# A change to a kernel

A Trainium2 kernel in Tile for eight cores. Each change is traced through the code before it is run; then its result is given, and at the end why.

## The inputs

From the reference program:

~~~python
kernel_name = 'mk_conv_attn_hybrid_d2_conv_nhwc96_acec33'
~~~

The reference program's inputs, by name, type and shape, before any split over the cores:

~~~text
x: bfloat16 [8, 64, 64, 96]
L0_conv_in_proj_w: bfloat16 [384, 96]
L0_conv_conv_w: bfloat16 [192, 1, 3, 3]
L0_conv_conv_b: bfloat16 [192]
L0_conv_x_proj_w: bfloat16 [4, 38, 192]
L0_conv_dt_proj_w: bfloat16 [4, 192, 6]
L0_conv_dt_proj_b: bfloat16 [4, 192]
L0_conv_A_logs: bfloat16 [768, 16]
L0_conv_Ds: bfloat16 [768]
L0_conv_ln_g: bfloat16 [192]
L0_conv_ln_b: bfloat16 [192]
L0_conv_out_proj_w: bfloat16 [96, 192]
L1_attn_Wqkv: bfloat16 [96, 288]
L1_attn_bqkv: bfloat16 [288]
L1_attn_Wff: bfloat16 [96, 96]
L1_attn_bff: bfloat16 [96]
L1_ffn_W1: bfloat16 [384, 96]
L1_ffn_b1: bfloat16 [384]
L1_ffn_W2: bfloat16 [96, 384]
L1_ffn_b2: bfloat16 [96]
~~~

## The kernel

This version passes the check below. Parts that the changes do not touch are left out, as marked.

~~~python
import concourse.bass as bass
from concourse import mybir
from concourse.masks import make_identity
BF = mybir.dt.bfloat16
F16 = mybir.dt.float16
F32 = mybir.dt.float32
U16 = mybir.dt.uint16
ACT = mybir.ActivationFunctionType
OP = mybir.AluOpType
AX = mybir.AxisListType
PSUM = bass.MemoryType.PSUM
DRAM = bass.MemoryType.DRAM
L = 4096
HL = 2048
D = 192
def input_shard_spec():
    return {"x": (("core_a", "core_b", "hbm"), None, None, None)}
def bc(ap, shape):
    return ap.to_broadcast(shape)
def kernel(tc, ins, outs):
    nc = tc.nc
    x_d = ins["x"][0].rearrange("h w c -> (h w) c")
    out_d = outs[0]
    from contextlib import ExitStack
    with ExitStack() as top:
        cst = top.enter_context(tc.tile_pool(name="cst", bufs=1))
        drm = top.enter_context(tc.tile_pool(name="drm", bufs=1, space=DRAM))
        main_stack = top.enter_context(ExitStack())
        identf = cst.tile([128, 128], F32, name="identf")
        make_identity(nc, identf[:])
        ident = cst.tile([128, 128], BF, name="ident")
        nc.vector.tensor_copy(ident[:], identf[:])
        sel = cst.tile([128, 16, 8, 16], BF, name="sel")
        nc.gpsimd.tensor_copy(
            sel[:], bc(ident[:].rearrange("p (g j) -> p g j", g=16).unsqueeze(3), [128, 16, 8, 16]))
        self_f = cst.tile([128, 8], F32, name="self_f")
        nc.vector.tensor_reduce(self_f[:], identf[:].rearrange("p (j n) -> p j n", n=16), axis=AX.X, op=OP.add)
        selY = cst.tile([128, 8], BF, name="selY")
        nc.vector.tensor_copy(selY[:], self_f[:])
        eighth = cst.tile([128, 128], BF, name="eighth")
        nc.vector.memset(eighth[:], 0.125)
        mhalf = cst.tile([128, 32], F32, name="mhalf")
        nc.vector.memset(mhalf[:], -0.5)
        acol = cst.tile([128, 96], F32, name="acol")
        alog = cst.tile([128, 96], BF, name="alog")
        dtb = cst.tile([128, 6], F32, name="dtb")
        wbcA = cst.tile([128, 2, 64], BF, name="wbcA")
        wbcB = cst.tile([128, 2, 64], BF, name="wbcB")
        wdA = cst.tile([128, 4, 128], BF, name="wdA")
        wdB = cst.tile([128, 4, 128], BF, name="wdB")
        wdA2 = cst.tile([128, 2, 128], BF, name="wdA2")
        wdB2 = cst.tile([128, 2, 128], BF, name="wdB2")
        for t in (wbcB, wdB, wdB2):
            nc.gpsimd.memset(t[:], 0.0)
        diagA = cst.tile([128, 128], BF, name="diagA")
        diagB = cst.tile([128, 64], BF, name="diagB")
        def quant(v):
            u = v.bitcast(U16)
            nc.vector.tensor_scalar(out=u, in0=u, scalar1=3221225472.0, scalar2=3221225472.0, op0=OP.add,
                                    op1=OP.subtract)
        idh = cst.tile([128, 128], F16, name="idh")
        nc.gpsimd.tensor_copy(idh[:], identf[:])
        wo1 = cst.tile([128, 96], BF, name="wo1")
        wo2 = cst.tile([128, 96], BF, name="wo2")
        nc.gpsimd.memset(wo2[:], 0.0)
        lgf = cst.tile([128, 4], F32, name="lgf")
        wq = cst.tile([97, 288], BF, name="wq")
        wff = cst.tile([96, 96], BF, name="wff")
        bff = cst.tile([1, 96], BF, name="bff")
        wqTb = cst.tile([96, 97], BF, name="wqTb")
        maskb = cst.tile([96, 96], BF, name="maskb")
        w1T = cst.tile([96, 384], F16, name="w1T")
        w2T = cst.tile([128, 3, 96], F16, name="w2T")
        b1q = cst.tile([128, 3], F32, name="b1q")
        b2q = cst.tile([128, 96], F16, name="b2q")
        wzT = cst.tile([96, 192], BF, name="wzT")
        y13D = drm.tile([L, D], BF, name="y13D")
        bcD = [drm.tile([64, L], BF, name=f"bcD{p}") for p in range(2)]
        xnD = drm.tile([96, L], BF, name="xnD")
        duD = [[drm.tile([128, L], BF, name=f"duD{p}{t}") for t in range(3)] for p in range(2)]
        big = main_stack.enter_context(tc.tile_pool(name="big", bufs=1))
        X13A = big.tile([128, 2, HL], BF, name="X13A", tag="xb0")
        X13B = big.tile([128, 2, HL], BF, name="X13B", tag="xb1")
        X02A = big.tile([128, 2, HL], BF, name="X02A")
        X02B = big.tile([128, 2, HL], BF, name="X02B")
        with tc.tile_pool(name="pro", bufs=1) as pro, tc.tile_pool(name="pps", bufs=1, space=PSUM) as pps:
            wzero = pro.tile([128, 512], BF, name="wzero")
            nc.vector.memset(wzero[:], 0.0)
            def warm(n):
                wp_ = pps.tile([128, 512], F32, name="warm", tag="cv", bufs=4)
                for _ in range(n):
                    nc.tensor.matmul(wp_[:], wzero[:, 0:128], wzero[:], start=True, stop=True)
            xl = pro.tile([128, 4, 8, 96], BF, name="xl")
# ... lines 94 to 96 left out
            winA = pro.tile([128, 96], BF, name="winA")
            winB = pro.tile([128, 96], BF, name="winB")
            wz1 = pro.tile([128, 96], BF, name="wz1")
            wz2 = pro.tile([64, 96], BF, name="wz2")
# ... lines 101 to 107 left out
            cwA = pro.tile([128, 9], BF, name="cwA")
            cwB = pro.tile([128, 9], BF, name="cwB")
# ... lines 110 to 113 left out
            cb16 = pro.tile([128, 2], BF, name="cb16")
# ... lines 115 to 117 left out
            cbf = pro.tile([128, 2], F32, name="cbf")
            nc.vector.tensor_copy(cbf[:], cb16[:])
            def prep_tail_weights():
                wo = pro.tile([96, D], BF, name="wo")
                nc.gpsimd.dma_start(out=wo[:], in_=ins["L0_conv_out_proj_w"][:, :])
                lgb = pro.tile([128, 4], BF, name="lgb")
# ... lines 124 to 128 left out
                p = pps.tile([128, 2, 96], BF, name="wtp", tag="tp", bufs=2)
# ... lines 130 to 137 left out
                qtp = pps.tile([96, 97], BF, name="qtp", tag="tp", bufs=2)
                nc.tensor.transpose(qtp[:], wq[:, 0:96], ident[0:97, 0:97])
                nc.vector.tensor_copy(wqTb[:], qtp[:])
                e6 = pro.tile([6, 6, 16], F32, name="e6")
                nc.vector.tensor_copy(e6[:], bc(identf[0:6, 0:6].unsqueeze(2), [6, 6, 16]))
                mkp = pps.tile([96, 96], F32, name="mkp", tag="tp", bufs=2)
# ... lines 144 to 146 left out
                w1 = pro.tile([128, 3, 96], BF, name="w1")
                nc.gpsimd.dma_start(out=w1[:], in_=ins["L1_ffn_W1"].rearrange("(a p) c -> p a c", p=128))
                w2 = pro.tile([96, 384], BF, name="w2")
                nc.gpsimd.dma_start(out=w2[:], in_=ins["L1_ffn_W2"][:, :])
                b1 = pro.tile([128, 3], BF, name="b1")
                nc.gpsimd.dma_start(out=b1[:], in_=ins["L1_ffn_b1"].rearrange("(a p) -> p a", p=128))
                b2 = pro.tile([128, 96], BF, name="b2")
                nc.gpsimd.dma_start(out=b2[:], in_=ins["L1_ffn_b2"].rearrange("(o d) -> o d", o=1).to_broadcast([128, 96]))
                b1h = pro.tile([128, 3], F16, name="b1h")
# ... lines 156 to 160 left out
                for a in range(3):
                    p = pps.tile([96, 128], BF, name="w1p", tag="tp", bufs=2)
                    nc.tensor.transpose(p[:], w1[:, a, :], ident[:])
                    nc.vector.tensor_copy(w1T[:, 128 * a:128 * a + 128], p[:])
                    p = pps.tile([128, 96], BF, name="w2p", tag="tp", bufs=2)
# ... lines 166 to 170 left out
            wt = pro.tile([96, 18, 128], BF, name="wt")
            for t, (w_, c_) in enumerate(((winA, cwA), (winB, cwB))):
                sc = pro.tile([128, 9, 96], BF, name="sc", tag="sc", bufs=2)
                nc.vector.tensor_tensor(out=sc[:], in0=bc(w_[:].unsqueeze(1), [128, 9, 96]),
                                        in1=bc(c_[:].unsqueeze(2), [128, 9, 96]), op=OP.mult)
                for q in range(3):
                    wp = pps.tile([96, 3, 128], BF, name="wp", tag="tp", bufs=2)
# ... lines 178 to 180 left out
            xp = pro.tile([96, 66, 66], BF, name="xp")
# ... lines 182 to 184 left out
            for q in range(4):
                for jg in range(2):
                    tp = pps.tile([96, 4, 128], BF, name="tp", tag="tp", bufs=2)
                    for j in range(4):
                        nc.tensor.transpose(tp[:, j, :], xl[:, q, 4 * jg + j, :], ident[:])
                    nc.scalar.copy(xpv[:, q, 4 * jg:4 * jg + 4], tp[:].rearrange("c j (h w) -> c j h w", w=8))
            warm(8)
            st = pro.tile([96, 8, 6], F32, name="st")
            for i in range(8):
                nc.vector.bn_stats(st[:, i, :], xp[:, 1 + 8 * i:9 + 8 * i, 1:65])
            mv = pro.tile([96, 2], F32, name="mv")
            nc.vector.bn_aggr(mv[:], st[:].rearrange("p a b -> p (a b)"))
            ms = pro.tile([96, 2], F32, name="ms")
# ... lines 198 to 200 left out
            e3 = pro.tile([32, 32, 3], F32, name="e3")
            nc.vector.tensor_copy(e3[:], bc(identf[0:32, 0:32].unsqueeze(2), [32, 32, 3]))
            gmp = pps.tile([96, 96], F32, name="gmp", tag="tp", bufs=2)
            e3f = e3[:].rearrange("p a b -> p (a b)")
            nc.tensor.matmul(gmp[:], e3f, e3f, start=True, stop=True)
            gm = pro.tile([96, 96], F32, name="gm")
            nc.vector.tensor_copy(gm[:], gmp[:])
            gsp = pps.tile([96, 2], F32, name="gsp", tag="tp", bufs=2)
            nc.tensor.matmul(gsp[:], gm[:], ms[:], start=True, stop=True)
            gs = pro.tile([96, 2], F32, name="gs")
            nc.vector.tensor_scalar(out=gs[:], in0=gsp[:], scalar1=1.0 / 3.0, scalar2=None, op0=OP.mult)
            warm(8)
            gv = pro.tile([96, 4], F32, name="gv")
# ... lines 214 to 220 left out
            zp = pps.tile([96, 192], BF, name="zp", tag="tp", bufs=2)
# ... lines 222 to 224 left out
            xn = pro.tile([96, 4, 8, 128], BF, name="xn")
# ... lines 226 to 229 left out
            def prep_scalars():
                al = pro.tile([96, 128], BF, name="al")
                nc.sync.dma_start(out=al[:], in_=ins["L0_conv_A_logs"].rearrange("(q j) n -> q (j n)", j=8))
                alp = pps.tile([128, 96], BF, name="alp", tag="tp", bufs=2)
# ... lines 234 to 236 left out
                dt16 = pro.tile([128, 6], BF, name="dt16")
# ... lines 238 to 243 left out
                ds16 = pro.tile([128, 8], BF, name="ds16")
# ... lines 245 to 247 left out
                dsum = pro.tile([128, 2], F32, name="dsum")
# ... lines 249 to 251 left out
            def prep_proj():
                rd = pro.tile([38, 4, 192], BF, name="rd")
                nc.gpsimd.memset(rd[:], 0.0)
                dtl = pro.tile([128, 4, 6], BF, name="dtl")
                dtl2 = pro.tile([64, 4, 6], BF, name="dtl2")
# ... lines 257 to 259 left out
                for k in range(4):
                    dp = pps.tile([6, 192], BF, name="dp", tag="tp", bufs=2)
# ... lines 262 to 264 left out
                xpw = pro.tile([38, 4, 256], BF, name="xpw")
# ... lines 266 to 268 left out
                for k in range(4):
                    ph, hi = (0, k // 2) if k % 2 == 1 else (1, k // 2)
                    for t in range(2):
                        wx = pps.tile([128, 224], F32, name="wx", tag="tp", bufs=2)
# ... lines 273 to 276 left out
                        if t == 0:
                            nc.vector.tensor_copy(wbcA[:, ph, 32 * hi:32 * hi + 32], wx[:, 0:32])
                            nc.scalar.copy(wdA[:, k, :], wx[:, 32:160])
                            nc.vector.tensor_copy(wdA2[:, ph, 64 * hi:64 * hi + 64], wx[:, 160:224])
                        else:
                            r = slice(64 * ph, 64 * ph + 64)
                            nc.vector.tensor_copy(wbcB[r, ph, 32 * hi:32 * hi + 32], wx[r, 0:32])
                            nc.scalar.copy(wdB[r, k, :], wx[r, 32:160])
                            nc.vector.tensor_copy(wdB2[r, ph, 64 * hi:64 * hi + 64], wx[r, 160:224])
            for hb in range(8):
# ... lines 287 to 291 left out
                for t, (xo, xs) in enumerate(((X02A, X13A), (X02B, X13B))):
                    cp = pps.tile([128, 512], F32, name="cp", tag="cv", bufs=4)
# ... lines 294 to 296 left out
                                         xp[:, 8 * hb + dy:8 * hb + dy + 8, dx:dx + 64],
                                         start=(tap == 0), stop=(tap == 8))
                    nc.scalar.activation(xo[:, :, 256 * hb:256 * hb + 256].rearrange("p e i -> p i e"),
                                         cp[:].rearrange("p (i e) -> p i e", e=2), ACT.Silu, bias=cbf[:, t:t + 1])
                    for e in range(2):
                        nc.vector.tensor_copy(
                            xs[:].rearrange("p f (v g t) -> p t f v g", g=2, t=32)[:, 4 * hb:4 * hb + 4, :, :, e],
                            xo[:, e, 256 * hb:256 * hb + 256].rearrange("p (q f v) -> p q f v", q=4, f=2))
        ws = top.enter_context(ExitStack())
        wk = ws.enter_context(tc.tile_pool(name="wk", bufs=1, reuse_waits="tile"))
        mps = ws.enter_context(tc.tile_pool(name="mps", bufs=1, space=PSUM, reuse_waits="tile"))
        def prep_a():
            nc.scalar.activation(acol[:], alog[:], ACT.Exp)
            nc.vector.tensor_scalar(out=acol[:], in0=acol[:], scalar1=-1.0, scalar2=None, op0=OP.mult)
        KS = ((1, 3), (0, 2))
        state = [dict(B=[None, None], C=[None, None], D=[None] * 3, T=[None, None]) for _ in range(2)]
        XS = ((X13A, X13B), (X02A, X02B))
        SLOT = {(0, "B", 0): "B0", (0, "B", 1): "B1", (0, "C", 0): "C0", (0, "C", 1): "C1",
                (1, "B", 0): "xb0", (1, "B", 1): "xb1", (1, "C", 0): "T0", (1, "C", 1): "C0",
                (0, "D", 0): "Dl0", (0, "D", 1): "Dl1", (0, "D", 2): "Dl2",
                (1, "D", 0): "Dl0", (1, "D", 1): "Dl1", (1, "D", 2): "B1",
                (0, "T", 0): "T0", (0, "T", 1): "T1", (1, "T", 0): "B0", (1, "T", 1): "T1"}
        def flat(t):
            return t[:].rearrange("p e i -> p (e i)")
        def array(ph, kind, i):
            if state[ph][kind][i] is None:
                state[ph][kind][i] = big.tile([128, L], BF, name=f"{kind}{ph}{i}", tag=SLOT[ph, kind, i])
            return state[ph][kind][i]
        def task_bc(ph, e, hh, eng, tag="tmp"):
            XAf, XBf = flat(XS[ph][0]), flat(XS[ph][1])
            c0 = HL * e + 1024 * hh
            hold = []
            def one():
                rp = mps.tile([128, 1024], F32, name="rp", tag="rep", bufs=2)
                for c in range(2):
                    q = slice(c0 + 512 * c, c0 + 512 * c + 512)
                    o = rp[0:64, 512 * c:512 * c + 512]
                    nc.tensor.matmul(o, wbcA[:, ph, :], XAf[:, q], start=True, stop=False)
                    nc.tensor.matmul(o, wbcB[:, ph, :], XBf[:, q], start=False, stop=True)
                t = wk.tile([128, 1024], BF, name="bct", tag=tag, bufs=2 if tag == "tmp" else 4)
                (nc.vector.tensor_copy if eng == "dve" else nc.scalar.copy)(t[0:64, :], rp[0:64, :])
                hold.append(t)
            def two():
                nc.sync.dma_start(out=bcD[ph][:, 2048 * hh + 1024 * e:2048 * hh + 1024 * e + 1024], in_=hold[0][0:64, :])
            return one, two
        def load_bc(ph, kind, i, e, hh):
            r0 = 32 * i + 16 * "BC".index(kind)
            c0 = HL * e + 1024 * hh
            dst = array(ph, kind, i)
            src = bcD[ph][r0:r0 + 16, 2048 * hh + 1024 * e:2048 * hh + 1024 * e + 1024]
            nc.sync.dma_start(out=dst[:, c0:c0 + 1024], in_=bc(src.unsqueeze(0), [8, 16, 1024]))
        def task_d(ph, t, e, hh, eng, tag="tmp"):
            XAf, XBf = flat(XS[ph][0]), flat(XS[ph][1])
            dl = array(ph, "D", t)
            if t < 2:
                k = KS[ph][t]
                w1, w2, bcol = wdA[:, k, :], wdB[:, k, :], k
            else:
                w1, w2, bcol = wdA2[:, ph, :], wdB2[:, ph, :], 4 + ph
            c0 = HL * e + 1024 * hh
            s = slice(c0, c0 + 1024)
            hold = []
            def one():
                rp = mps.tile([128, 1024], F32, name="rp", tag="rep", bufs=2)
                for c in range(2):
                    q = slice(c0 + 512 * c, c0 + 512 * c + 512)
                    o = rp[:, 512 * c:512 * c + 512]
                    nc.tensor.matmul(o, w1, XAf[:, q], start=True, stop=False)
                    nc.tensor.matmul(o, w2, XBf[:, q], start=False, stop=True)
                nc.scalar.activation(dl[:, s], rp[:], ACT.Softplus, bias=dtb[:, bcol:bcol + 1])
            def two():
                du = wk.tile([128, 1024], BF, name="dut", tag=tag, bufs=2 if tag == "tmp" else 4)
                eng.tensor_tensor(out=du[:], in0=dl[:, s], in1=(XAf if t < 2 else XBf)[:, s], op=OP.mult)
                hold.append(du)
            def three():
                nc.sync.dma_start(out=duD[ph][t][:, 2048 * hh + 1024 * e:2048 * hh + 1024 * e + 1024], in_=hold[0][:])
            return one, two, three
        def task_t(ph, which, e, c, eng):
            t = e if which == 0 else 2
            s = slice(HL * e + 512 * c, HL * e + 512 * c + 512)
            hold = []
            def one():
                tmp = wk.tile([128, 2, 512], BF, name="tt", tag="tmp", bufs=2)
                p0 = 2048 * (c // 2) + 1024 * e + 512 * (c % 2)
                nc.sync.dma_start(out=tmp[:, 0, :], in_=duD[ph][t][:, p0:p0 + 512])
                eng.tensor_tensor(out=tmp[:, 1, :], in0=state[ph]["B"][e][:, s], in1=state[ph]["C"][e][:, s], op=OP.mult)
                hold.append(tmp)
            def two():
                tmp = hold[0]
                dst = array(ph, "T", which)
                ps = mps.tile([128, 1024], F32, name="rp", tag="rep", bufs=2)
                nc.tensor.matmul(ps[:, 0:512], eighth[:], tmp[:, 1, :], start=True, stop=True)
                hold.extend((dst, ps))
            def three():
                tmp, dst, ps = hold
                nc.vector.tensor_tensor(out=dst[:, s], in0=ps[:, 0:512], in1=tmp[:, 0, :], op=OP.mult)
            return one, two, three
        ysbs = [big.tile([128, 32, D], BF, name="ysb13", tag="ysb"), None]
        y13h = [None, None]
        zT = [None, None]
        late = {}
        halves = []
        for ph in range(2):
            for gp in range(12):
                for d in range(2):
                    for gi in range(2):
                        for n_ in range(2):
                            halves.append(dict(ph=ph, g=2 * gp + gi, d=d, n=n_, hh=n_ if d == 0 else 1 - n_))
        N = len(halves)
        NP = N // 2
        def rep_exp(u, es, dst):
            g, d, o = u["g"], u["d"], 1024 * u["hh"]
            k = KS[u["ph"]][d]
            t, r = (d, g) if g < 16 else (2, (g - 16) + 8 * d)
            lhs = sel[:, r].rearrange("p j n -> p (j n)")
            Dv = state[u["ph"]]["D"][t][:].rearrange("p (e i) -> p e i", e=2)
            rp = mps.tile([128, 1024], F32, name="rp", tag="rep", bufs=2)
            for c in range(2):
                for q, e in enumerate(es):
                    nc.tensor.matmul(rp[:, 512 * c:512 * c + 512], lhs, Dv[:, e, o + 512 * c:o + 512 * c + 512],
                                     start=(q == 0), stop=(q == len(es) - 1))
            nc.scalar.activation(dst[:], rp[:], ACT.Exp, scale=acol[:, k * 24 + g:k * 24 + g + 1])
        def stage_du(h):
            u = halves[h]
            g, o = u["g"], 1024 * u["hh"]
            t = u["d"] if g < 16 else 2
            r = g if g < 16 else (g - 16) + 8 * u["d"]
            u["du"] = wk.tile([128, 2, 1024], BF, name="du", tag="du", bufs=3)
            nc.sync.dma_start(out=u["du"][:].rearrange("p e i -> p (e i)"),
                              in_=bc(duD[u["ph"]][t][8 * r:8 * r + 8, 2 * o:2 * o + 2048].unsqueeze(1), [8, 16, 2048]))
        def stage_a(h):
            u = halves[h]
            ph, g, d, hh = u["ph"], u["g"], u["d"], u["hh"]
            S = state[ph]
            o = 1024 * hh
            if "du" not in u:
                stage_du(h)
            du = u["du"]
            b = wk.tile([128, 2, 1024], BF, name="b", tag="b", bufs=4)
            Bv = S["B"][d][:].rearrange("p (e i) -> p e i", e=2)
            (nc.vector if h < 3 else nc.gpsimd).tensor_tensor(out=b[:], in0=du[:], in1=Bv[:, :, o:o + 1024], op=OP.mult)
            u["b"] = b
        def stage_as(h):
            u = halves[h]
            u["as_"] = wk.tile([128, 1024], BF, name="as_", tag="as", bufs=4)
            rep_exp(u, (1 - u["d"],), u["as_"])
        def stage_P(h):
            u = halves[h]
            u["P"] = wk.tile([128, 1024], BF, name="P", tag="P", bufs=4)
            rep_exp(u, (0, 1), u["P"])
        def stage_af(h):
            u = halves[h]
            u["af"] = wk.tile([128, 1024], BF, name="af", tag="af", bufs=4)
            rep_exp(u, (u["d"],), u["af"])
        def stage_m2(h):
            u = halves[h]
            m2 = wk.tile([128, 1024], BF, name="m2", tag="m2", bufs=2)
            nc.vector.tensor_tensor(out=m2[:], in0=u["as_"][:], in1=u["b"][:, u["d"]], op=OP.mult)
            u["m2"] = m2
        def stage_s(h):
            u = halves[h]
            sp = mps.tile([128, 1024], F32, name="sp", tag="sp", bufs=1)
            for c in range(2):
                q = slice(512 * c, 512 * c + 512)
                nc.tensor.matmul(sp[:, q], ident[:], u["b"][:, 1 - u["d"], q], start=True, stop=False)
                nc.tensor.matmul(sp[:, q], ident[:], u["m2"][:, q], start=False, stop=True)
            u["sp"] = sp
        def stage_scan(h):
            u = halves[h]
            d = u["d"]
            s = 1 - d
            X = u["X"] = wk.tile([128, 2, 1026], BF, name="X", tag="X", bufs=2)
            z = 0 if d == 0 else 1024
            if u["n"] == 0:
                nc.vector.memset(X[:, s, z:z + 1], 0.0)
                init = 0.0
            else:
                v = halves[h - 1]["X"]
                init = v[:, s, 1024 - z:1025 - z]
            u["init"] = init
            P, sp = u["P"], u["sp"]
            xo = X[:, s, 1 - d:1025 - d]
            if d == 0:
                nc.vector.tensor_tensor_scan(xo, P[:], sp[:], init, OP.mult, OP.add)
            else:
                nc.vector.tensor_tensor_scan(xo[:, ::-1], P[:, ::-1], sp[:, ::-1], init, OP.mult, OP.add)
        def stage_carry(h):
            u = halves[h]
            if u["n"]:
                s, z = 1 - u["d"], 1024 * u["d"]
                nc.scalar.copy(u["X"][:, s, z:z + 1], u["init"])
        cur = {}
        def stage_c(h):
            u = halves[h]
            f, X = u["d"], u["X"]
            nc.vector.tensor_tensor(out=X[:, f, 1 - f:1025 - f], in0=u["af"][:], in1=X[:, 1 - f, f:f + 1024], op=OP.mult)
        def stage_c2(h):
            u = halves[h]
            d, X, o = u["d"], u["X"], 1024 * u["hh"]
            hC = wk.tile([128, 2, 1024], BF, name="hC", tag="hC", bufs=2)
            Cv = state[u["ph"]]["C"][d][:].rearrange("p (e i) -> p e i", e=2)
            nc.vector.tensor_tensor(out=hC[:], in0=X[:, :, 1 - d:1025 - d], in1=Cv[:, :, o:o + 1024], op=OP.mult)
            u["hC"] = hC
        def rows(o, q, r):
            a = o + 512 * q + r
            return slice(a, a + 509, 4)
        def stage_y(h):
            u = halves[h]
            ph, g, d, hh, hC = u["ph"], u["g"], u["d"], u["hh"], u["hC"]
            S = state[ph]
            gi = g % 2
            if gi == 0 and d == 0 and u["n"] == 0:
                cur["yps"] = mps.tile([128, 2, 32, 8], F32, name="yps", tag="yps", bufs=2)
                cur["first"] = True
            yps = cur["yps"]
            for q in range(2):
                for r in range(4):
                    for e in range(2):
                        nc.tensor.matmul(yps[:, gi, 16 * hh + 8 * q + 2 * r + e, :], hC[:, e, rows(0, q, r)], selY[:],
                                         start=cur["first"], stop=False, skip_group_check=True)
                        cur["first"] = False
            last = d == 1 and u["n"] == 1 and gi == 1
            k = 4 * d + 2 * gi + u["n"]
            if g < 2:
                todo = [(a, b) for a in (g - 1, g) for b in range(32)] if last else []
            else:
                todo = [(g - gi + k // 4, b) for b in range(8 * (k % 4), 8 * (k % 4) + 8)]
            T = S["T"]
            for gg, j in todo:
                hq, q, r, e = j // 16, j // 8 % 2, j // 2 % 4, j % 2
                if g < 16:
                    tt, rt = T[0], ident[:, 8 * gg:8 * gg + 8]
                else:
                    c0 = 8 * (gg - 16) + 64 * e
                    tt, rt = T[1], ident[:, c0:c0 + 8]
                end = last and (gg, j) == todo[-1] and ph == 0
                nc.tensor.matmul(yps[:, gg % 2, j, :], tt[:, rows(HL * e + 1024 * hq, q, r)], rt, start=False,
                                 stop=end, skip_group_check=True)
                if ph == 1:
                    if g < 16:
                        xt, rt = X02A, diagA[:, 8 * gg:8 * gg + 8]
                    else:
                        xt, rt = X02B, diagB[:, 8 * (gg - 16):8 * (gg - 16) + 8]
                    nc.tensor.matmul(yps[:, gg % 2, j, :], xt[:, e, rows(1024 * hq, q, r)], rt, start=False,
                                     stop=False, skip_group_check=True)
            if last and ph == 1 and g == 1:
                late["finish"] = lambda: finish(ph, g, yps)
            elif last:
                finish(ph, g, yps)
        def finish(ph, g, yps):
            if True:
                if ph == 1:
                    for i in range(2):
                        nc.tensor.matmul(yps[:, :, 16 * i:16 * i + 16, :], ident[:],
                                         y13h[i][:, :, 8 * g - 8:8 * g + 8].rearrange("p j (g d) -> p g j d", g=2),
                                         start=False, stop=i == 1, skip_group_check=True)
                if ph == 1 and g == 1:
                    ysbs[1] = big.tile([128, 32, D], BF, name="ysb02", tag="ysb")
                nc.scalar.copy(ysbs[ph][:, :, 8 * g - 8:8 * g + 8].rearrange("p j (g d) -> p g j d", g=2), yps[:])
                if ph == 0 and g == 23:
                    nc.sync.dma_start(out=y13D[:].rearrange("(q p j) d -> p q (j d)", q=4, p=128),
                                      in_=ysbs[0][:].rearrange("p (q j) d -> p q (j d)", q=4))
        def load_y13(i, q, wh):
            if q == 0 and wh == 0:
                y13h[i] = big.tile([128, 16, D], BF, name=f"y13h{i}", tag=("C1", "Dl2")[i])
            yv = y13D[:].rearrange("(w j q h) d -> w q h j d", w=8, j=8, q=4)
            for w in range(4 * wh, 4 * wh + 4):
                nc.sync.dma_start(out=y13h[i][w:w + 121:8, 8 * q:8 * q + 8, :], in_=yv[w, 2 * i + q])
        def task_z(q):
            hold = []
            def one():
                if q == 0:
                    zT[0] = big.tile([128, L], BF, name="zTA", tag="Dl0")
                    zT[1] = big.tile([128, L], BF, name="zTB", tag="Dl1")
                xc = wk.tile([96, 1024], BF, name="xc", tag="tmp", bufs=2)
                nc.sync.dma_start(out=xc[:], in_=xnD[:, 1024 * q:1024 * q + 1024])
                hold.append(xc)
            def two():
                for zt, a in ((zT[0], 0), (zT[1], 64)):
                    rp = mps.tile([128, 1024], F32, name="rp", tag="rep", bufs=2)
                    for c in range(2):
                        nc.tensor.matmul(rp[:, 512 * c:512 * c + 512], wzT[:, a:a + 128],
                                         hold[0][:, 512 * c:512 * c + 512], start=True, stop=True)
                    nc.scalar.activation(zt[:, 1024 * q:1024 * q + 1024], rp[:], ACT.Silu)
            return one, two
        def load_x():
            late["x"] = big.tile([128, 4, 768], BF, name="xres", tag="B0")
            nc.sync.dma_start(out=late["x"][:], in_=x_d.rearrange("(q p j) c -> p q (j c)", q=4, p=128))
        plan, front = {}, {}
        def at(h, *fns):
            plan.setdefault(h, []).extend(fns)
        def pt(fn, *a):
            return lambda: fn(*a)
        def staged(h, gaps, fns):
            for fn, gap in zip(fns, gaps):
                if gap:
                    front.setdefault(h + gap, []).append(fn)
                else:
                    at(h, fn)
        order = ((0, 0), (1, 0), (0, 1), (1, 1))
        rorder = ((0, 1), (1, 1), (0, 0), (1, 0))
        pool, dve = nc.gpsimd, nc.vector
        def now(fns):
            for fn in fns:
                fn()
        for k in (0, 2):
            for e, hh in order[k:k + 2]:
                now(task_bc(0, e, hh, "dve", "P"))
            for e, hh in order[k:k + 2]:
                now(task_d(0, 0, e, hh, dve, "af"))
            for e, hh in order[k:k + 2]:
                load_bc(0, "B", 0, e, hh)
            stage_du(k // 2)
        for e, hh in rorder:
            now(task_d(0, 1, e, hh, dve, "P"))
        for e, hh in order[:2]:
            load_bc(0, "C", 0, e, hh)
        prep_a()
        for i, (e, hh) in enumerate(rorder):
            if i < 2:
                at(-2, pt(load_bc, 0, "C", 0, *order[2 + i]))
            at(-2 + i // 2, pt(load_bc, 0, "B", 1, e, hh))
            at(i // 2, pt(load_bc, 0, "C", 1, e, hh))
            staged(i, (0, 1, 1), task_t(0, 0, 0, i, dve))
            staged(min(4 + i, 6), (0, 1, 1), task_t(0, 0, 1, i, dve))
        for i, (e, hh) in enumerate(order):
            staged(12 + 4 * i, (0, 1, 2), task_d(0, 2, e, hh, pool))
        for i in range(8):
            staged(30 + 2 * i, (0, 1, 1), task_t(0, 1, i // 4, i % 4, pool))
        for i, (e, hh) in enumerate(order):
            staged(48 + 3 * i, (0, 1), task_bc(1, e, hh, "act"))
            at(60, pt(load_bc, 1, "B", 0, e, hh))
            at(61, pt(load_bc, 1, "B", 1, e, hh))
            at(67, pt(load_bc, 1, "C", 0, e, hh))
            staged(65 + 3 * i, (0, 1, 2), task_d(1, 0, e, hh, pool))
            staged(77 + 3 * i, (0, 1, 2), task_d(1, 1, *rorder[i], pool))
            at(NP - 3, pt(load_bc, 1, "C", 1, *rorder[i]))
            staged(NP - 6 + i, (0, 1, 1), task_t(1, 0, 0, i, pool))
            staged(NP + 1 + i, (0, 1, 1), task_t(1, 0, 1, i, pool))
            staged(NP + 14 + 4 * i, (0, 1, 2), task_d(1, 2, e, hh, pool))
            staged(NP + 68 + 4 * i, (0, 2), task_z(i))
        for i in range(8):
            staged(NP + 32 + 2 * i, (0, 1, 1), task_t(1, 1, i // 4, i % 4, pool))
            at(NP + 3 + i, pt(load_y13, i // 4, i // 2 % 2, i % 2))
        at(NP + 12, lambda: late["finish"]())
        at(NP + 67, load_x)
        ET = mybir.EngineType
        with tc.manual_schedule(engines={ET.PE, ET.Activation, ET.DVE, ET.Pool, ET.SP}):
            for h in range(-5, N + 2):
                if 0 <= h - 2 < N:
                    stage_y(h - 2)
                if 0 <= h < N:
                    stage_scan(h)
                if 0 <= h + 3 < N:
                    stage_P(h + 3)
                if 0 <= h + 1 < N:
                    stage_s(h + 1)
                if 0 <= h < N:
                    stage_carry(h)
                for fn in front.pop(h, []) + plan.pop(h, []):
                    fn()
                if h + 4 < N and h + 4 >= 0:
                    stage_a(h + 4)
                if 0 <= h + 2 < N:
                    stage_af(h + 2)
                if 0 <= h + 5 < N:
                    stage_as(h + 5)
                if 0 <= h - 1 < N:
                    stage_c(h - 1)
                if 0 <= h + 2 < N:
                    stage_m2(h + 2)
                if 0 <= h - 1 < N:
                    stage_c2(h - 1)
        assert not plan and not front
        ws.close()
        tl = top.enter_context(tc.tile_pool(name="tl", bufs=1, reuse_waits="tile"))
        tps = top.enter_context(tc.tile_pool(name="tps", bufs=1, space=PSUM, reuse_waits="tile"))
        J = 32
        y = ysbs[1]
        zTA, zTB, xres = zT[0], zT[1], late["x"]
        wqf = tl.tile([97, 288], F32, name="wqf")
        nc.gpsimd.tensor_copy(wqf[:], wq[:])
        wfff = tl.tile([96, 96], F32, name="wfff")
        nc.gpsimd.tensor_copy(wfff[:], wff[:])
        bfff = tl.tile([1, 96], F32, name="bfff")
        nc.gpsimd.tensor_copy(bfff[:], bff[:])
        wqT = tl.tile([96, 97], F32, name="wqT")
        nc.gpsimd.tensor_copy(wqT[:], wqTb[:])
        elast = tl.tile([1, 97], F32, name="elast")
        nc.gpsimd.memset(elast[:, 0:96], 0.0)
        nc.gpsimd.memset(elast[:, 96:97], 1.0)
        yn = tl.tile([128, J, D], BF, name="yn")
        t1h = [big.tile([128, 16, 96], F32, name=f"t1{i}", tag=("Dl2", "B1")[i]) for i in range(2)]
        def t1(j, n=4):
            return t1h[j // 16][:, j % 16:j % 16 + n, :]
        ygA = big.tile([128, J, 128], BF, name="ygA", tag="C0")
        ygB = big.tile([128, J, 128], BF, name="ygB", tag="C1")
        tn = big.tile([128, J, 98], F16, name="tn", tag="xb0")
        nc.gpsimd.memset(tn[:, :, 96:98], 1.0)
        tnT = big.tile([97, J, 128], F16, name="tnT", tag="xb1")
        x2 = big.tile([128, J, 96], F16, name="x2", tag="X02A")
        xqT = big.tile([96, J, 128], F16, name="xqT", tag="X02B")
        res = big.tile([128, 4, 768], BF, name="res", tag="T0")
        every = [tl.tile([128, 8, 768], BF, name=f"every{q}") for q in range(4)]
        def warm(n):
            p = tps.tile([128, 512], F32, name="warm", tag="warm")
            for _ in range(n):
                nc.tensor.matmul(p[:], ident[:], zTA[:, 0:512], start=True, stop=True)
        class Norm:
            def __init__(self, nm, n, eps):
                self.n, self.eps = n, eps
                self.st = tl.tile([128, J, 6], F32, name=nm + "st", tag="lnst", bufs=2)
                self.mu, self.rs, self.nb, self.df = (tl.tile([128, J], F32, name=nm + s, tag="ln" + s, bufs=2)
                                                      for s in ("mu", "rs", "nb", "df"))
            def bn(self, src, j0, n):
                for j in range(j0, j0 + n):
                    nc.vector.bn_stats(self.st[:, j, :], src(j))
            def math(self, q):
                st = self.st
                s = slice(8 * q, 8 * q + 8)
                mu, rs, df = self.mu[:, s], self.rs[:, s], self.df[:, s]
                nc.vector.tensor_tensor(out=df, in0=st[:, s, 1], in1=st[:, s, 4], op=OP.subtract)
                nc.vector.tensor_tensor(out=rs, in0=st[:, s, 2], in1=st[:, s, 5], op=OP.add)
                nc.vector.tensor_tensor(out=df, in0=df, in1=df, op=OP.mult)
                nc.vector.scalar_tensor_tensor(out=rs, in0=rs, scalar=4.0 / self.n, in1=df, op0=OP.mult, op1=OP.add)
                nc.vector.tensor_scalar(out=rs, in0=rs, scalar1=0.25, scalar2=self.eps, op0=OP.mult, op1=OP.add)
                nc.vector.tensor_tensor(out=mu, in0=st[:, s, 1], in1=st[:, s, 4], op=OP.add)
                nc.vector.tensor_scalar(out=mu, in0=mu, scalar1=0.5, scalar2=None, op0=OP.mult)
            def root(self, q):
                s = slice(8 * q, 8 * q + 8)
                nc.scalar.activation(self.rs[:, s], self.rs[:, s], ACT.Sqrt)
            def stats(self, src, q):
                self.bn(src, 8 * q, 8)
                self.math(q)
                self.root(q)
            def bias(self, q):
                s = slice(8 * q, 8 * q + 8)
                nc.vector.reciprocal(self.rs[:, s], self.rs[:, s])
                nc.vector.scalar_tensor_tensor(out=self.nb[:, s], in0=self.mu[:, s], scalar=-1.0, in1=self.rs[:, s],
                                               op0=OP.mult, op1=OP.mult)
            def apply(self, dst, src, j, act):
                if act:
                    nc.scalar.activation(dst, src, ACT.Identity, scale=self.rs[:, j:j + 1], bias=self.nb[:, j:j + 1])
                else:
                    nc.vector.tensor_scalar(out=dst, in0=src, scalar1=self.mu[:, j:j + 1], scalar2=self.rs[:, j:j + 1],
                                            op0=OP.subtract, op1=OP.mult)
        n0 = Norm("n0", 192.0, 1e-5)
        n1 = Norm("n1", 96.0, 1e-5)
        def gate(q):
# ... lines 746 to 749 left out
            for j4 in range(8 * q, 8 * q + 8, 4):
                pA = tps.tile([128, 4, 128], BF, name="pA", tag="tr", bufs=2)
                pB = tps.tile([128, 4, 128], BF, name="pB", tag="tr2", bufs=2)
# ... lines 753 to 761 left out
                po = tps.tile([128, 4, 96], F32, name="po", tag="po", bufs=2)
# ... lines 763 to 765 left out
                for j in range(4):
                    nc.tensor.matmul(po[:, j, :], ygA[:, j4 + j, :], wo1[:], start=False, stop=False, skip_group_check=True)
                    nc.tensor.matmul(po[:, j, :], ygB[:, j4 + j, :], wo2[:], start=False, stop=j == 3,
                                     skip_group_check=True)
                nc.scalar.copy(t1(j4), po[:])
        gps = tps.tile([97, 97], F32, name="gps", tag="gps")
        def gram(q):
            warm(3)
            n1.bias(q)
            for j in range(8 * q, 8 * q + 8):
                n1.apply(tn[:, j, 0:96], t1h[j // 16][:, j % 16, :], j, j % 2)
            for j4 in range(8 * q, 8 * q + 8, 4):
                pA = tps.tile([97, 4, 128], F16, name="pA2", tag="tr", bufs=2)
                for j in range(4):
                    nc.tensor.transpose(pA[:, j, :], tn[:, j4 + j, 0:97], idh[:])
                    nc.tensor.matmul(gps[:], tn[:, j4 + j, 0:97], tn[:, j4 + j, 0:97], start=(j4 + j == 0),
                                     stop=(j4 + j == J - 1))
                nc.scalar.copy(tnT[:, j4:j4 + 4, :], pA[:])
        y_of, t_of = (lambda j: y[:, j, :]), (lambda j: t1h[j // 16][:, j % 16, :])
        for i in range(7):
# ... lines 786 to 793 left out
        hqs = [big.tile([128, 3, 512], F16, name=f"hq{i}", tag=("T1", "B0")[i]) for i in range(2)]
        G = tl.tile([97, 97], F32, name="G")
        nc.vector.tensor_copy(G[:], gps[:])
        def small(lhsT, rhs, m, n, nm, mul=None, extra=None):
            p = tps.tile([m, n], F32, name=nm + "p", tag="po", bufs=2)
            nc.tensor.matmul(p[:], lhsT, rhs, start=True, stop=extra is None)
            if extra is not None:
                nc.tensor.matmul(p[:], extra[0], extra[1], start=False, stop=True)
            o = tl.tile([m, n], F32, name=nm)
            if mul is None:
                nc.vector.tensor_copy(o[:], p[:])
            else:
                nc.vector.tensor_tensor(out=o[:], in0=p[:], in1=mul, op=OP.mult)
            return o
        T2 = small(G[:], wqf[:, 96:192], 97, 96, "T2")
        KVT = small(wqf[:, 192:288], T2[:], 96, 96, "KVT", mul=maskb[:])
        M1 = small(KVT[:], wfff[:], 96, 96, "M1")
        Mf = small(wqT[:], M1[:], 97, 96, "Mf", extra=(elast[:], bfff[:]))
        M = tl.tile([97, 96], BF, name="M")
        Ml = tl.tile([97, 96], BF, name="Ml")
# ... lines 814 to 816 left out
        def attend(g):
            po = tps.tile([128, 4, 96], F32, name="po2", tag="po", bufs=2)
            for j in range(4):
                nc.tensor.matmul(po[:, j, :], tnT[:, 4 * g + j, :], M[:], start=True, stop=False)
                nc.tensor.matmul(po[:, j, :], tnT[:, 4 * g + j, :], Ml[:], start=False, stop=True)
            nc.vector.tensor_tensor(out=t1(4 * g), in0=po[:], in1=t1(4 * g), op=OP.add)
            n2.bn(t_of, 4 * g, 4)
        G8 = 8
        hpb = {}
        def ffn_in(u):
            if u % 2 == 0:
                n2.bias(u // 2)
            for j in range(4 * u, 4 * u + 4):
                n2.apply(x2[:, j, :], t1h[j // 16][:, j % 16, :], j, j % 2)
            quant(x2[:, 4 * u:4 * u + 4, :])
        def ffn_t(u):
            pA = tps.tile([96, 4, 128], F16, name="pA3", tag="tr", bufs=2)
            for j in range(4):
                nc.tensor.transpose(pA[:, j, :], x2[:, 4 * u + j, :], idh[:])
            nc.scalar.copy(xqT[:, 4 * u:4 * u + 4, :], pA[:])
        def ffn_h(u):
            hq = hqs[u % 2]
            for a in range(3):
                hp = tps.tile([128, 512], F32, name="hp", tag="tr2", bufs=2)
                nc.tensor.matmul(hp[:], w1T[:, 128 * a:128 * a + 128],
                                 xqT[:, 4 * u:4 * u + 4, :].rearrange("p j l -> p (j l)"), start=True, stop=True)
                nc.scalar.copy(hq[:, a, :], hp[:])
                nc.vector.tensor_scalar(out=hq[:, a, :], in0=hq[:, a, :], scalar1=b1q[:, a:a + 1], scalar2=0.0,
                                        op0=OP.add, op1=OP.max)
            quant(hq[:])
        def ffn_o(u):
            hq = hqs[u % 2]
            po = tps.tile([128, 4, 96], F32, name="po3", tag="po", bufs=2)
            for j in range(4):
                for a in range(3):
                    nc.tensor.matmul(po[:, j, :], hq[:, a, 128 * j:128 * j + 128], w2T[:, a, :],
                                     start=(a == 0), stop=(a == 2))
            yh = tl.tile([128, 4, 96], F16, name="yh", tag="yh", bufs=2)
            nc.scalar.copy(yh[:], po[:])
            nc.gpsimd.tensor_tensor(out=yh[:], in0=yh[:], in1=bc(b2q[:].unsqueeze(1), [128, 4, 96]), op=OP.add)
            nc.gpsimd.tensor_tensor(out=res[:, u // 2, 384 * (u % 2):384 * (u % 2) + 384].rearrange("p (j c) -> p j c", j=4),
                                    in0=t1(4 * u), in1=yh[:], op=OP.add)
        ov = out_d.rearrange("r h w c -> r (h w) c").rearrange("r (q p j) c -> q p r (j c)", q=4, p=128)
        with tc.collective(replica_groups=[list(range(8))], shared_outs=[e[:] for e in every], sems=4) as cc:
            def send(q):
                cc.remote_dma_broadcast_einops(every[q][:], res[:, q, :], remote_sem=cc.sems[q],
                                               repeat="R p f -> S p R f")
            def receive(q):
                cc.wait_inc(cc.sems[q], 16, acquire=[every[q][:]])
                nc.sync.dma_start(out=ov[q, :, 0:4], in_=every[q][:, 0:4])
                nc.sync.dma_start(out=ov[q, :, 4:8], in_=every[q][:, 4:8])
# ... lines 868 to 898 left out
~~~

## The check

Each version is built for the chip and then run in the instruction-level simulator with its race detector on. The run must end, and the outputs must be finite and agree with the reference within bounds. A version can fail by a data race, a semaphore race, a deadlock, NaN or inf, wrong values, a read of memory that it has not written, or a refusal by the build. The simulator fills memory that was never written with NaN and refuses most reads of bytes that still belong to an earlier tile. Tile gives a tile its slot at its first write; tiles of one tag take their slots in the order in which the code first writes them, while other ready work may be reordered; a deadlock over slots is found when the kernel is built.

## Change 1, to the kernel above

~~~diff
--- before.py
+++ after.py
@@ -371,6 +371,7 @@
             def three():
                 nc.sync.dma_start(out=duD[ph][t][:, 2048 * hh + 1024 * e:2048 * hh + 1024 * e + 1024], in_=hold[0][:])
             return one, two, three
+        mid = []
         def task_t(ph, which, e, c, eng):
             t = e if which == 0 else 2
             s = slice(HL * e + 512 * c, HL * e + 512 * c + 512)
@@ -387,10 +388,11 @@
                 ps = mps.tile([128, 1024], F32, name="rp", tag="rep", bufs=2)
                 nc.tensor.matmul(ps[:, 0:512], eighth[:], tmp[:, 1, :], start=True, stop=True)
                 hold.extend((dst, ps))
+                mid.append(three)
             def three():
                 tmp, dst, ps = hold
                 nc.vector.tensor_tensor(out=dst[:, s], in0=ps[:, 0:512], in1=tmp[:, 0, :], op=OP.mult)
-            return one, two, three
+            return one, two
         ysbs = [big.tile([128, 32, D], BF, name="ysb13", tag="ysb"), None]
         y13h = [None, None]
         zT = [None, None]
@@ -484,7 +486,7 @@
             u = halves[h]
             if u["n"]:
                 s, z = 1 - u["d"], 1024 * u["d"]
-                nc.scalar.copy(u["X"][:, s, z:z + 1], u["init"])
+                nc.vector.tensor_copy(u["X"][:, s, z:z + 1], u["init"])
         cur = {}
         def stage_c(h):
             u = halves[h]
@@ -617,12 +619,12 @@
                 at(-2, pt(load_bc, 0, "C", 0, *order[2 + i]))
             at(-2 + i // 2, pt(load_bc, 0, "B", 1, e, hh))
             at(i // 2, pt(load_bc, 0, "C", 1, e, hh))
-            staged(i, (0, 1, 1), task_t(0, 0, 0, i, dve))
-            staged(min(4 + i, 6), (0, 1, 1), task_t(0, 0, 1, i, dve))
+            staged(i, (0, 1), task_t(0, 0, 0, i, dve))
+            staged(4 + i, (0, 1), task_t(0, 0, 1, i, dve))
         for i, (e, hh) in enumerate(order):
             staged(12 + 4 * i, (0, 1, 2), task_d(0, 2, e, hh, pool))
         for i in range(8):
-            staged(30 + 2 * i, (0, 1, 1), task_t(0, 1, i // 4, i % 4, pool))
+            staged(30 + 2 * i, (0, 1), task_t(0, 1, i // 4, i % 4, pool))
         for i, (e, hh) in enumerate(order):
             staged(48 + 3 * i, (0, 1), task_bc(1, e, hh, "act"))
             at(60, pt(load_bc, 1, "B", 0, e, hh))
@@ -631,12 +633,12 @@
             staged(65 + 3 * i, (0, 1, 2), task_d(1, 0, e, hh, pool))
             staged(77 + 3 * i, (0, 1, 2), task_d(1, 1, *rorder[i], pool))
             at(NP - 3, pt(load_bc, 1, "C", 1, *rorder[i]))
-            staged(NP - 6 + i, (0, 1, 1), task_t(1, 0, 0, i, pool))
-            staged(NP + 1 + i, (0, 1, 1), task_t(1, 0, 1, i, pool))
+            staged(NP - 6 + i, (0, 1), task_t(1, 0, 0, i, pool))
+            staged(NP + 1 + i, (0, 1), task_t(1, 0, 1, i, pool))
             staged(NP + 14 + 4 * i, (0, 1, 2), task_d(1, 2, e, hh, pool))
             staged(NP + 68 + 4 * i, (0, 2), task_z(i))
         for i in range(8):
-            staged(NP + 32 + 2 * i, (0, 1, 1), task_t(1, 1, i // 4, i % 4, pool))
+            staged(NP + 32 + 2 * i, (0, 1), task_t(1, 1, i // 4, i % 4, pool))
             at(NP + 3 + i, pt(load_y13, i // 4, i // 2 % 2, i % 2))
         at(NP + 12, lambda: late["finish"]())
         at(NP + 67, load_x)
@@ -665,6 +667,8 @@
                     stage_c(h - 1)
                 if 0 <= h + 2 < N:
                     stage_m2(h + 2)
+                while mid:
+                    mid.pop(0)()
                 if 0 <= h - 1 < N:
                     stage_c2(h - 1)
         assert not plan and not front
~~~

### Trace

1. The hunks in diff order.
- `mid = []` adds a Python list; it touches no memory.
- In `task_t`, `two` now ends with `mid.append(three)`, and the return becomes `one, two`. It touches `ps` (tag "rep", bufs=2), `tmp` (tag "tmp", bufs=2) and `dst` (T arrays, slots T0, T1, B0).
- `stage_carry` moves from `nc.scalar.copy` to `nc.vector.tensor_copy`, on one column of X.
- The `staged` calls for `task_t` go to gaps `(0, 1)`, and `min(4 + i, 6)` becomes `4 + i`.
- `while mid: mid.pop(0)()` is added between `stage_m2(h + 2)` and `stage_c2(h - 1)`.

2. Names. `three` is defined after `two` in the body, but `two` runs only after `task_t` has returned, so the closure holds it. `mid` is created before the main loop. `now` is called only with `task_bc` and `task_d`, so no `two` of a T task runs outside the loop. All six `task_t` calls have two gaps, so `zip` drops nothing. The last T task starts at NP+32+14 = 142 (N = 192, NP = 96), its `two` runs at 143, and the drain empties `mid` in that same trip. No product is lost.

3. Start trips of the T tasks. For `which` 0, e=0, `one` runs at 0, 1, 2, 3 and `two` plus `three` at 1, 2, 3, 4. For e=1, `one` now runs at 4, 5, 6, 7 and the rest at 5, 6, 7, 8. Is T0 complete before its first read? `stage_y` with g<2 has an empty `todo` until `last`, which is half 7 (gi=1, d=1, n=1). `stage_y(7)` runs at trip 9. The final T0 write is traced in trip 8, so the reader comes after the writer and Tile draws the dependency.

4. The same question for T1 and phase 1. T(0,1) starts at 30..44 and ends at 45; g=16 begins at half 64, so the readers are much later. T(1,0) has its e=0 part at 91..94 and its e=1 part at 98..101; the first reader is half 103, at trip 105. T(1,1) ends at 143, while g=16 of phase 1 starts at half 160. Each write precedes its read.

5. Destination slots. T(1,0) takes tag B0 from B(0,0). The last d=0 half of phase 0 is 91, and `stage_a(91)` is traced at trip 87. The first write of T(1,0) is at trip 91. T(1,1) takes T1 from T(0,1), whose last phase 0 reads are those of half 95, at trip 97; the new write is at trip 129. Delaying `three` within one trip keeps the order of those tags.

6. The rep ring is the delicate part. Before, `three` directly followed `two`. Now trip h emits: P(h+3) rp, `two` writes `ps`, af(h+2) rp, as(h+5) rp, and only then `three`. Take trip 1 with slots R0 and R1: if P(4) holds R0, `ps` takes R1, af(3) takes R0 after the P exp, and as(6) may take R1. The matmuls of as(6) may therefore precede, in program text, the last read of the tile whose slot they take. Can that close a cycle?

7. Follow the wait. On PE, as(6), if it takes R1, waits for the release of `ps`, hence for `three` on DVE. DVE order in trip 1 is scan(1), carry(1), the `one` product of task i=1, c(0), m2(3), `three`, c2(0). scan(1) needs P(1) from trip -2 and sp(1) from trip 0. The `one` product needs loaded B and C and a tmp slot. c(0) needs af(0) from trip -2 and X(0). m2(3) needs as_(3) from trip -2 and b(3) from trip -1. `three` needs the eighth matmul, earlier on PE than as(6), and the tmp DMA from trip 0. None needs as(6) or anything behind it on PE, so DVE reaches `three` and R1 is freed.

8. General trip: m2(h+2) uses as_(h+2) issued at trip h-3, and c(h-1) uses af(h-1), also at trip h-3. The m2 slot (bufs=2) for h+2 needs m2(h), read by `stage_s(h)` at trip h-1. On PE, `stage_s(h+1)` needs scan(h) and m2(h+1), both before `three` on DVE. af(h+2)'s rep slot needs the P(h+3) exp, whose P slot needs scan(h-1). The graph is acyclic. This needs each engine to keep its own order rather than one global order; `manual_schedule(engines={...})` names a set of engines, and the slot is granted at first write, which is when PE would wait.

9. Could two `ps` tiles be held in one trip? The `two` trips are 1–4, 5–8, odd 31–45, 91–94, 98–101 and odd 129–143, all distinct. The old `min` put i=2 and i=3 both at 6, so trip 7 would have held both rep slots; `4 + i` removes that case.

10. Other users of rep in those trips: `task_d(0, 2)` runs at 12..24, `task_bc(1)` at 48..57, `task_d(1)` at 65..86 and 110..122, `task_z` from 164 on. None meets a `two` trip. `late["finish"]` at 108 uses yps, not rep.

11. The tmp ring. At trip 1 `two(0)` still holds tmp A while `one(1)` takes tmp B; `three(0)` then ends A. At trip 2 `one(2)` takes A. At most two are live, which equals bufs=2. The last `task_d` before the 90 group issues its DMA at 88, and the next at 110 follows 101. The SP load of a new tmp waits for no `three` of its own trip.

12. PSUM hazards. `ps` spans two banks and only columns 0:512 are written and read, so `three` reads no unwritten word. It has one PSUM input, `ps`, and the SBUF input `tmp[:, 0, :]`, as a VectorE instruction may. The as matmul into the same banks waits for the tile's release, which depends on all accessors, `three` included. PE's af matmul lies in the other rep tile's banks.

13. The carry. `nc.vector.tensor_copy(u["X"][:, s, z:z + 1], u["init"])` copies a bf16 [128,1] column between SBUF tiles, legal on VectorE. For d=0, z=0 and the scan writes 1..1024; for d=1, z=1024 and the scan writes 0..1023, so the column is disjoint. `init` is in X(h-1), finished by scan(h-1) and alive until c2(h-1), later in this trip. The reader c(h) is at trip h+1. The Trainium skill warns that VectorE's DRAIN alone does not make a same-engine read-after-write safe: here scan(h-1) to carry and carry to c(h) are tile accesses, so Tile emits the waits. The old ACT hop goes away together with its cross-engine waits.

14. The omitted lines cover preparation, gating and the tail; none lies in the main loop touched here.

15. Weighing: no data is read early, no slot is overrun, and nothing new is illegal. The riskiest access is the as(h+5) matmul into `ps`'s slot ahead of `three` in program text; it closes because every DVE instruction before `while mid:` depends only on work PE issued earlier. The residue is a build that resolves slots in one global order, which would be a deadlock. The forecast is a pass.

Verdict before the run: it passes the check (chance of passing: 80 in 100).

### Result

The version passed the check.

## Why change 1 passed

A near version deadlocked:

~~~text
concourse.bass_interp.DeadlockException: Deadlock detected!
Tile tt_1300 (needed by I-1301, InstDMACopy from kernel.py::382) is waiting for a slot of tag 'tmp' of pool 'wk' (bufs=2); all of that tag's slots are held by tt_1241, tt_1297.
If the tiles on a line above must be live at the same time, raise bufs= for their tag or give some of them another tag.
Core 0, ins I-1304, InstDMACopy from kernel.py::427 deadlocked waiting for instruction I-1301, InstDMACopy from kernel.py::382 to start in instruction I-1304
Core 0, ins I-1306, InstTensorTensor from kernel.py::439 deadlocked waiting for instruction I-1304, InstDMACopy from kernel.py::427 to complete in instruction I-1306
[cut]
~~~

From that version to this one:

~~~diff
--- before.py
+++ after.py
@@ -621,5 +621,5 @@
             at(i // 2, pt(load_bc, 0, "C", 1, e, hh))
             staged(i, (0, 1), task_t(0, 0, 0, i, dve))
-            staged(min(4 + i, 6), (0, 1), task_t(0, 0, 1, i, dve))
+            staged(4 + i, (0, 1), task_t(0, 0, 1, i, dve))
         for i, (e, hh) in enumerate(order):
             staged(12 + 4 * i, (0, 1, 2), task_d(0, 2, e, hh, pool))
~~~

Tag `tmp` has two slots, and this change moves `three`, the last reader of a `tmp` tile, to `while mid:`, after every `one` of the same trip. With `4 + i`, the e=1 tasks start at trips 4, 5, 6 and 7. Each trip then opens one new tile while only the previous task's tile waits for its `three`, so two are live. The tile of the task before that was released by `three` a trip earlier.

In the near version `min(4 + i, 6)` starts i=2 and i=3 both at trip 6. The tile of i=1, opened at trip 5, is still held until the drain at the end of trip 6, so three tiles are wanted. The message fits: `tt_1300` waits while `tt_1241` and `tt_1297` hold both slots, likely the tiles of i=3, i=1 and i=2. The product of i=3 stands on DVE ahead of the `three` that frees `tt_1241`, and needs the slot itself. That closes the cycle (likely; the message is cut before DVE). `I-1304` and `I-1306` are waiters behind it.

The kernel before the change had the same `min`, but ran `three` from `front`, ahead of `plan`'s two `one` calls.

The rule, from code and message: the release of a slot must not stand behind an instruction that needs that slot on the same in-order engine.

On a chip. No chip run of this version is shown, and a pass in the simulator leaves that open.

The trace in hindsight. The forecast was right. Step 11 decided it: at most two `tmp` tiles live against `bufs=2`, and no new load waits on a `three` of its own trip. Step 9 saw that the old `min` doubles up i=2 and i=3, but followed only the rep slots at trip 7; the near run stops over `tmp`, with trip 6 as the likely place, and step 11 did not apply its own count to that start list. Step 15 ranked the rep ring as the riskiest place, while the demonstrated limit was `tmp`. The pass settles step 15's doubt about a build-time deadlock over slots for this version. Step 14's words on omitted preparation and tail lines cannot be checked; the main loop itself is printed.

To carry over. When a tile's last reader is moved later within a loop trip, count for each tag the tiles opened before that reader in the same trip, including starts that a `min` puts on one trip. Then check that no instruction needing the freed slot stands ahead of the reader on its own engine.
